# A change to a kernel

A Trainium2 kernel in raw Bass. Each change is traced through the code before it is run; then its result is given, and at the end why.

## The inputs

The reference program's inputs, by name, type and shape:

~~~text
x: float32 [8, 512, 256]
ctx_1024: float32 [8, 512, 256]
mask_1x1xSxS2_bk0: bool [1, 1, 512, 512]
L0_attn_Wq_down: float32 [256, 1024]
L0_attn_Wk_down: float32 [256, 1024]
L0_attn_Wv_down: float32 [256, 1024]
L0_attn_Wq_up_c: float32 [64, 8]
L0_attn_Wq_up_e: float32 [64, 8]
L0_attn_Wk_up_c: float32 [64, 8]
L0_attn_Wk_up_e: float32 [64, 8]
L0_attn_Wv_up: float32 [64, 16]
L0_attn_Wc: float32 [256, 256]
L0_xattn_w_q: float32 [256, 256]
L0_xattn_b_q: float32 [256]
L0_xattn_w_k: float32 [256, 256]
L0_xattn_b_k: float32 [256]
L0_xattn_w_v: float32 [256, 256]
L0_xattn_b_v: float32 [256]
L0_xattn_w_o: float32 [256, 256]
L0_xattn_b_o: float32 [256]
L0_ffn_router_w: float32 [256, 8]
L0_ffn_router_b: float32 [8]
L0_ffn_w1: float32 [8, 256, 1024]
L0_ffn_b1: float32 [8, 1024]
L0_ffn_w2: float32 [8, 1024, 256]
L0_ffn_b2: float32 [8, 256]
~~~

## The kernel

This version passes the check below. Parts that the changes do not touch are left out, as marked.

~~~python
import concourse.bass as bass
from concourse import mybir
from contextlib import ExitStack
F32 = mybir.dt.float32
F32R = mybir.dt.float32r
BF16 = mybir.dt.bfloat16
I32 = mybir.dt.int32
U8 = mybir.dt.uint8
ALU = mybir.AluOpType
ACT = mybir.ActivationFunctionType
AX = mybir.AxisListType
P = 128
B, S, C = 8, 512, 256
H, DH = 16, 16
LAT = 64
TT = S // P
KT = C // P
GROUPS, GH = 4, 4
PAIRS = H // 2
TURNS = 2 * B
NG = TURNS * GROUPS
SPAN = 16 * GROUPS
KEY_ROW = 3
SHIFT_ROW = 63
P1_ROWS = 63
ST_ROWS = 64
VW = DH + 1
VROW = H * VW + 16
BIG = float(2 ** 30)
EPS = 1e-5
E_N, DFF, CAP = 8, 1024, 512
NT = B * TT
NTOK = B * S
ROW = C + E_N
AHEAD = 13
ORDER = {"pv": 0, "st": 1, "p1": 2}
M_KINDS = ("xt", "qk", "v", "mt", "og", "ot", "y", "xt3", "lg", "bo")
def is_cross(t):
    return t >= B
def turned_by_vector(s):
    return s[0] == "qk" and s[1] == 0 and s[3] == 1
def pooled(s):
    return s[0] == "qk" and (not is_cross(s[1]) or s[2] == 0) and not turned_by_vector(s)
def high_first(s):
    return s[0] in ("xt", "ot") or (s[0] == "qk" and is_cross(s[1]) and s[2] == 1) or by_scalar(s)
def by_scalar(s):
    return s[0] == "xt3" or (s[0] == "v" and (is_cross(s[1]) or s[1] == 0)) or (s[0] == "qk" and is_cross(s[1]) and s[2] == 0)
def second_reader(s):
    return high_first(s) and not by_scalar(s)
def program():
    at = {}
    def put(u, *step):
        at.setdefault(u, []).append(step)
# ... lines 54 to 70 left out
        far, near, own, after = (SPAN * (t + i) for i in (-2, -1, 0, 1))
# ... lines 72 to 104 left out
    base = SPAN * (B - 2)
# ... lines 106 to 119 left out
def ordinals(steps, of):
    place = {}
    for s in steps:
        if of(s):
            place[s] = len(place)
    return place
STEPS = program()
M = ordinals(STEPS, lambda s: s[0] in M_KINDS)
BY_M = sorted(M, key=M.get)
HI = ordinals(STEPS, high_first)
FREED = ordinals([s[1:] if s[0] == "rest" else s for s in STEPS if not (s[0] in M_KINDS and second_reader(s))],
                 lambda s: s[0] in M_KINDS and not by_scalar(s))
PO = ordinals(STEPS, pooled)
def attention(nc, x_in, x1, x_out, table, dram, ident, identb, logits):
    ctx = ExitStack()
    with ctx:
        def sb(n, shape, dt):
            return ctx.enter_context(nc.sbuf_tensor(n, shape, dt))
        def sem(n):
            return ctx.enter_context(nc.semaphore(n))
# ... lines 140 to 181 left out
        zero = sb("zero", [P, 1], F32)
# ... lines 183 to 197 left out
        ps_p1 = ctx.enter_context(nc.psum_tensor("ps_p1", [P, 3, S], F32))
        ps_st = ctx.enter_context(nc.psum_tensor("ps_st", [P, 2, S], F32))
        ps_o = ctx.enter_context(nc.psum_tensor("ps_o", [P, S], F32))
        ps_m = ctx.enter_context(nc.psum_tensor("ps_m", [P, 2, S], F32))
# ... lines 202 to 256 left out
        STACK_DMAS = 12
        MASK_LINKS = 9
        x_v = [a.rearrange("(b t p) c -> b p t c", b=B, p=P) for a in (x_in, x1, x_out, table)]
        key_dram = nc.dram_tensor("key_mask", [1, S], F32).ap()
        def width(g, kt):
            return 0 if is_cross(g // GROUPS) else kt * P
        def keys_of(g, qt):
            return S if is_cross(g // GROUPS) else (qt + 1) * P
        def p1_tile(n):
            return n % 2, n // 2 % TT, n // 8
        def evicted(engine, s):
            if by_scalar(s):
                engine.wait_ge(h_done, HI[s] + 1)
            else:
                engine.wait_ge(m_free, FREED[s] + 1)
        def rope_of(s):
            return rope2 if PO[s] in (1, 3, 5) else rope
        def m_bank(s):
            return ps_m[:, M[s] % 2, :]
        turned = [ps_st[:, 0, :], ps_st[:, 1, :], ps_o[:, :]]
        def head_order(w):
            return w.rearrange("p (r d j) -> p r d j", r=2, d=DH)
        def head_from(bank):
            return bank.rearrange("p (j r d) -> p r d j", r=2, d=DH)
# ... lines 281 to 283 left out
            def xload(t):
                if t > 0:
                    sp.wait_ge(xn_ready, t)
                if is_cross(t):
                    sp.wait_ge(stored, 16 * (t - B + 1))
                sp.dma_start(xin[:, :, :], x_v[t // B][t % B]).then_inc(x_loaded, 16)
# ... lines 290 to 399 left out
            def link(ins):
                chain[0] += 1
                ins.then_inc(pool_chain, 1)
                pool.wait_ge(pool_chain, chain[0])
            def deviation(i):
                v, y, a = (lnw[:, i, k, :] for k in range(3))
                link(nc.gpsimd.tensor_scalar(out=v, in0=mv[:, i, :, 1], scalar1=1.0, scalar2=EPS, op0=ALU.mult, op1=ALU.add))
                link(nc.gpsimd.tensor_tensor(out=y, in0=v, in1=half_neg[:, :], op=ALU.pow))
                link(nc.gpsimd.tensor_tensor(out=a, in0=y, in1=y, op=ALU.mult))
                link(nc.gpsimd.tensor_tensor(out=a, in0=a, in1=v, op=ALU.mult))
                link(nc.gpsimd.tensor_scalar(out=a, in0=a, scalar1=-0.5, scalar2=1.5, op0=ALU.mult, op1=ALU.add))
                link(nc.gpsimd.tensor_tensor(out=y, in0=y, in1=a, op=ALU.mult))
            def normalize(x, i, done):
                for t in range(TT):
                    last = nc.gpsimd.tensor_scalar(out=xn[:, t, :], in0=x[:, t, :], scalar1=mv[:, i, t, 0:1],
                                                   scalar2=lnw[:, i, 1, t:t + 1], op0=ALU.subtract, op1=ALU.mult)
                last.then_inc(done, 1)
            def split(hi, lo, src, done):
                link(nc.gpsimd.tensor_scalar(out=hi, in0=src, scalar1=1.0, scalar2=0.0, op0=ALU.mult, op1=ALU.add))
                nc.gpsimd.tensor_tensor(out=lo, in0=src, in1=hi.bitcast(F32), op=ALU.subtract).then_inc(done, 1)
# ... lines 420 to 506 left out
            def fold(i):
                pe.wait_ge(down_loaded[i], 16)
                for half in range(2):
                    for j in range(4):
                        pair = 4 * half + j
                        last = nc.tensor.matmul(ps_p1[32 * j:32 * j + 32, i, half * C:(half + 1) * C], up[:, i, :],
                                                down[i][:, pair * C:(pair + 1) * C], start=True, stop=True)
                last.then_inc(prep_mm, 1)
            def turn_weights(i):
                pe.wait_ge(prep_raw, i + 1)
                for ct in range(KT):
                    for half in range(2):
                        at = ct * C + half * P
                        last = nc.tensor.transpose(turned[i][:, at:at + P], folded[i][:, half * C + ct * P:half * C + ct * P + P], ident[:, :])
                last.then_inc(prep_turned, 1)
            def three(out, w, wsl, x_h, x_l, xsl, x_first):
                n = 0
                for kt in range(KT):
                    for wp, xp in ((0, x_h), (0, x_l), (1, x_h)):
                        a, c = w(wp, kt)[:, wsl], xp[:, kt, xsl]
                        last = nc.tensor.matmul(out, c if x_first else a, a if x_first else c,
                                                start=(n == 0), stop=(n == 3 * KT - 1))
                        n += 1
                return last
            def keep_busy(bank, n):
                for _ in range(n):
                    nc.tensor.matmul(bank, identb[:, :], lower_t[:, 0, :], start=True, stop=True)
# ... lines 534 to 712 left out
            def clear(buf):
                for rows, value, done in ((kst, zero, kst_zero), (qst, unit, qst_ones)):
                    for half in range(2):
                        nc.scalar.activation(rows[:, buf, 4 * half:4 * half + 4, :], value[:, :].unsqueeze(2).to_broadcast([P, 4, S]),
                                             ACT.Copy).then_inc(done, 1)
            def raw(i):
                act.wait_ge(prep_mm, i + 1)
                nc.scalar.activation(folded[i], ps_p1[:, i, :], ACT.Copy).then_inc(prep_raw, 1)
            def high_qk(i):
                act.wait_ge(prep_turned, i + 1)
                for ct in range(KT):
                    last = nc.scalar.activation(head_order(wqk[:, 0, i, ct, :]), head_from(turned[i][:, ct * C:(ct + 1) * C]), ACT.Copy)
                last.then_inc(prep_hi, 1)
# ... lines 726 to 807 left out
        def _(dve):
            chain = [0]
            def link(ins):
                chain[0] += 1
                ins.then_inc(dve_chain, 1)
                dve.wait_ge(dve_chain, chain[0])
            links = [0]
            def mask_link(ins, waits=True):
                links[0] += 1
                ins.then_inc(mask_chain, 1)
                if waits:
                    dve.wait_ge(mask_chain, links[0])
            def run(steps):
                for s in steps:
# ... lines 822 to 923 left out
                    elif kind == "lg":
                        at = (s[1] - B) * TT + 2 * s[2]
                        nc.vector.tensor_tensor(out=logits[:, at:at + 2, :], in0=bank[:, 0:2 * E_N].rearrange("p (t e) -> p t e", e=E_N),
                                                in1=rb[:, :].unsqueeze(1).to_broadcast([P, 2, E_N]), op=ALU.add).then_inc(m_free, 1)
                    elif kind == "mt":
                        if s[1] > 0:
# ... lines 930 to 952 left out
            def low_qk(i):
                dve.wait_ge(prep_hi, i + 1)
                for ct in range(KT):
                    last = nc.vector.tensor_tensor(out=head_order(wqk[:, 1, i, ct, :]), in0=head_from(turned[i][:, ct * C:(ct + 1) * C]),
                                                   in1=head_order(wqk[:, 0, i, ct, :]).bitcast(F32), op=ALU.subtract)
                last.then_inc(prep_lo, 1)
# ... lines 959 to 982 left out
            nc.vector.tensor_tensor(out=wv[:, 1, :, :], in0=turned[2].rearrange("p (a c) -> p a c", a=KT),
                                    in1=wv[:, 0, :, :].bitcast(F32), op=ALU.subtract).then_inc(prep_lo, 1)
            run(STEPS[second:third])
            dve.wait_ge(small_loaded, 80)
            run(STEPS[third:fourth])
            dve.wait_ge(prep_hi, 4)
            nc.vector.tensor_tensor(out=wo[:, 1, :, :], in0=wc_raw.rearrange("p (a c) -> p a c", a=KT),
                                    in1=wo[:, 0, :, :].bitcast(F32), op=ALU.subtract).then_inc(prep_lo, 1)
            dve.wait_ge(mask_mm, 3)
            mask_link(nc.vector.tensor_copy(key_mask, ps_o[0:1, :]), False)
            run(STEPS[fourth:])
def mixture(nc, out, table, logits, dram, ident, identb):
    ctx = ExitStack()
    with ctx:
        def sb(n, shape, dt):
            return ctx.enter_context(nc.sbuf_tensor(f"moe_{n}", shape, dt))
        def sem(n):
            return ctx.enter_context(nc.semaphore(f"moe_{n}"))
        FT = DFF // P
        CT = CAP // P
        HI, LO = 32, 16
        HIGH, LOW, HALF = 8, 7, 0.5
        top = sb("top", [P, NT], F32)
        tot = sb("tot", [P, NT], F32)
        score = sb("score", [P, 2, P], F32)
        ge = sb("ge", [P, 2, 2, P], BF16)
        bits = sb("bits", [P, 2, P], I32)
# ... lines 1010 to 1031 left out
        place_hi = sb("place_hi", [P, E_N, NT], I32)
        place_lo = sb("place_lo", [P, E_N, NT], I32)
        one = sb("one", [P, P], F32)
        before = sb("before", [P, P], BF16)
        own_row = sb("own_row", [P, E_N], BF16)
        same = sb("same", [P, P], BF16)
        same_before = sb("same_before", [P, P], BF16)
        spread = sb("spread", [HI, P], F32)
        quarter = sb("quarter", [P, 4], F32)
        iota = sb("iota", [P, HI], I32)
        tile_no = sb("tile_no", [P, NT], I32)
        part_no = sb("part_no", [P, 1], F32)
        part_i = sb("part_i", [P, 1], I32)
        hot_hi = sb("hot_hi", [P, 2, NT, HI], BF16)
        hot_lo = sb("hot_lo", [P, 2, NT, LO], BF16)
        hot_id = sb("hot_id", [P, 2, NT, 2, LO], BF16)
        id_part = sb("id_part", [HI, 2, LO], F32)
        id_tok = sb("id_tok", [HI, 2, LO], F32)
        id_wide = sb("id_wide", [P, 2, LO], F32)
        ids = sb("ids", [P, E_N, CT], I32)
        w1r = sb("w1r", [P, 2, KT, DFF], F32)
        w2r = sb("w2r", [P, 2, FT, C], F32)
        w1 = sb("w1", [P, 2, 2, KT, DFF], F32R)
        w2 = sb("w2", [P, 2, 2, FT, C], F32R)
        b1 = sb("b1", [P, E_N, FT], F32)
        b2 = sb("b2", [P, E_N, C], F32)
        tok = sb("tok", [P, 2, CT, ROW], F32)
        tok_h = sb("tok_h", [P, 2, KT, CAP], F32R)
        tok_l = sb("tok_l", [P, 2, KT, CAP], F32R)
# ... lines 1061 to 1064 left out
        own = sb("own", [P, 2, CT], F32)
        ps_a = ctx.enter_context(nc.psum_tensor("moe_ps_a", [P, 2, S], F32))
        ps_h = ctx.enter_context(nc.psum_tensor("moe_ps_h", [P, 2, S], F32))
        ps_y = ctx.enter_context(nc.psum_tensor("moe_ps_y", [P, CT, S], F32))
# ... lines 1069 to 1081 left out
        score_turned = sem("score_turned")
        sums_ready = sem("sums_ready")
        begins_ready = sem("begins_ready")
        rank_ready = sem("rank_ready")
        place_turned = sem("place_turned")
        hot_ready = sem("hot_ready")
        id_sum = sem("id_sum")
        id_ready = sem("id_ready")
        id_spread = sem("id_spread")
        ids_ready = sem("ids_ready")
        gathers_begun = sem("gathers_begun")
        first_rows = [sem(f"first_rows_{c}") for c in range(CT)]
        gathered = [sem(f"gathered_{q}") for q in range(2)]
        w_loaded = [sem(f"w_loaded_{q}") for q in range(2)]
        w_high = sem("w_high")
        w_low = sem("w_low")
        t_ready = sem("t_ready")
        own_kept = sem("own_kept")
        t_high = sem("t_high")
        t_free = sem("t_free")
        g_ready = sem("g_ready")
        relu_done = sem("relu_done")
        hid_high = sem("hid_high")
        hid_low = sem("hid_low")
# ... lines 1106 to 1109 left out
        def hid(buf, e, ft):
            if e == E_N - 1 and ft >= 4:
                term = 0 if buf is hid_h else 1
                return w1[:, (e + 1) % 2, term, (ft - 4) // 2, (ft - 4) % 2 * CAP:((ft - 4) % 2 + 1) * CAP]
            return buf[:, (e * FT + ft) % 4, :]
        block = ctx.enter_context(nc.Block())
        @block.sync
        def _(sp):
            sp.dma_start(b1[:, :, :], dram["b1"]).then_inc(in_loaded, 16)
            sp.dma_start(b2[:, :, :], dram["b2"].partition_broadcast(P)).then_inc(in_loaded, 16)
            def weights(e):
                q = e % 2
                if e >= 2:
                    sp.wait_ge(w_high, 4 * (e - 1))
                    sp.wait_ge(w_low, 4 * (e - 1))
                sp.dma_start(w1r[:, q, :, :], dram["w1"][e].rearrange("(k p) f -> p k f", p=P)).then_inc(w_loaded[q], 16)
                sp.dma_start(w2r[:, q, :, :], dram["w2"][e].rearrange("(k p) f -> p k f", p=P)).then_inc(w_loaded[q], 16)
            weights(0)
# ... lines 1128 to 1131 left out
            for e in range(2, E_N):
                weights(e)
            sp.wait_ge(scattered, 16 * CT * E_N)
        @block.gpsimd
        def _(pool):
            n = 0
            for op in (
                lambda: nc.gpsimd.memset(one[:, :], 1.0),
                lambda: nc.gpsimd.memset(before[:, :], 1.0),
                lambda: nc.gpsimd.affine_select(out=before[:, :], in_=before[:, :], compare_op=ALU.is_gt, fill=0.0,
                                                base=0, pattern=[[1, P]], channel_multiplier=-1),
                lambda: nc.gpsimd.iota(iota[:, :], pattern=[[1, HI]], base=0, channel_multiplier=0),
                lambda: nc.gpsimd.iota(tile_no[:, :], pattern=[[1, NT]], base=0, channel_multiplier=0),
                lambda: nc.gpsimd.iota(part_i[:, :], pattern=[[1, 1]], base=0, channel_multiplier=1),
                lambda: nc.gpsimd.tensor_copy(part_no[:, :], part_i[:, :]),
                lambda: nc.gpsimd.memset(spread[:, :], 0.0),
                lambda: nc.gpsimd.affine_select(out=spread[:, :].rearrange("h (k j) -> h k j", j=4), in_=spread[:, :].rearrange("h (k j) -> h k j", j=4),
                                                compare_op=ALU.not_equal, fill=1.0, base=0, pattern=[[-1, HI], [0, 4]], channel_multiplier=1),
            ):
                n += 1
                op().then_inc(pool_chain, 1)
                pool.wait_ge(pool_chain, n)
            pool.sem_inc(consts, 1)
            def gather(e):
                q = e % 2
                pool.wait_ge(ids_ready, e + 1)
                if e >= 2:
                    pool.wait_ge(t_ready, KT * (e - 1))
                    pool.wait_ge(own_kept, e - 1)
                for c in range(CT):
                    nc.gpsimd.indirect_dma_start(out=tok[:, q, c, :], out_offset=None, in_=table[:, :],
                                                 in_offset=bass.IndirectOffsetOnAxis(ap=ids[:, e, c:c + 1], axis=0)
                                                 ).then_inc(gathered[q] if e > 0 else first_rows[c], 16)
            def scatter(e):
                if e > 0:
                    pool.wait_ge(scattered, 16 * CT * e)
                for c in range(CT):
                    pool.wait_ge(weighted, CT * e + (c + 1))
                    nc.gpsimd.indirect_dma_start(out=out[:, :], out_offset=bass.IndirectOffsetOnAxis(ap=ids[:, e, c:c + 1], axis=0),
                                                 in_=part[:, e % 2, c, :], in_offset=None, compute_op=ALU.add).then_inc(scattered, 16)
            pool.wait_ge(scores_stored, 16)
            gather(0)
# ... lines 1174 to 1180 left out
        def _(pe):
# ... lines 1182 to 1186 left out
            for k in range(HIGH + LOW):
# ... lines 1188 to 1192 left out
                pe.wait_ge(cnt_ready, k + 1)
                nc.tensor.matmul(ps_h[:, 0, 1:3], same[:, :], cnt[:, :], start=True, stop=True).then_inc(cnt_sum, 1)
            pe.wait_ge(sums_ready, 1)
            nc.tensor.matmul(ps_h[:, 1, 0:4], same_before[:, :], sums[:, :, :].rearrange("p k h -> p (k h)"), start=True, stop=False)
# ... lines 1197 to 1202 left out
            for h in range(2):
                last = nc.tensor.transpose(ps_a[:, 1, h * P:(h + 1) * P], rank[:, h, :], ident[:, :])
            last.then_inc(place_turned, 1)
            pe.wait_ge(consts, 1)
            def list_ids(e):
                q = e % 2
                pe.wait_ge(hot_ready, e + 1)
                if e > 0:
                    pe.wait_ge(ids_ready, e)
                if e >= 2:
                    pe.wait_ge(t_free, KT * (e - 1))
                for t in range(NT):
                    last = nc.tensor.matmul(ps_a[0:HI, 0, 0:2 * LO], hot_hi[:, q, t, :], hot_id[:, q, t, :, :].rearrange("p a b -> p (a b)"),
                                            start=(t == 0), stop=(t == NT - 1))
                last.then_inc(id_sum, 1)
            def spread_ids(e):
                pe.wait_ge(id_ready, e + 1)
                nc.tensor.matmul(ps_a[:, 0, 64:64 + LO], spread[:, :], id_tok[:, e % 2, :], start=True, stop=True).then_inc(id_spread, 1)
            def turn_first_tokens():
                pe.wait_ge(ids_ready, 2)
                for c in range(CT):
                    pe.wait_ge(first_rows[c], 16)
                    for k in range(KT):
                        last = nc.tensor.transpose(ps_a[:, k, c * P:(c + 1) * P], tok[:, 0, c, k * P:(k + 1) * P], ident[:, :])
                        if c == CT - 1:
                            last.then_inc(t_ready, 1)
            def turn_tokens(e, k):
                q = e % 2
                pe.wait_ge(gathered[q], 16 * CT * (e // 2 + q))
                if k == 0:
                    pe.wait_ge(ids_ready, min(e + 2, E_N))
                pe.wait_ge(t_free, KT * (e - 1) + k + 1)
                for c in range(CT):
                    last = nc.tensor.transpose(ps_a[:, k, c * P:(c + 1) * P], tok[:, q, c, k * P:(k + 1) * P], ident[:, :])
                last.then_inc(t_ready, 1)
            def hidden(e, ft):
                q, i = e % 2, e * FT + ft
                if i >= 2:
                    pe.wait_ge(relu_done, i - 1)
                    pe.wait_ge(hid_high, i - 1)
                n = 0
                for k in range(KT):
                    if ft == 0:
                        pe.wait_ge(t_free, KT * e + k + 1)
                    for wp, xp in ((0, tok_h), (0, tok_l), (1, tok_h)):
                        last = nc.tensor.matmul(ps_h[:, i % 2, :], w1[:, q, wp, k, ft * P:(ft + 1) * P], xp[:, q, k, :],
                                                start=(n == 0), stop=(n == 3 * KT - 1))
                        n += 1
                last.then_inc(g_ready, 1)
            def result(e, ft):
                q, i = e % 2, e * FT + ft
                pe.wait_ge(hid_low, i + 1)
                if ft == 0 and e > 0:
                    pe.wait_ge(weighted, CT * e)
                for c in range(CT):
                    at = slice(c * P, (c + 1) * P)
                    for n, (xp, wp) in enumerate(((hid_h, 0), (hid_h, 1), (hid_l, 0))):
                        last = nc.tensor.matmul(ps_y[:, c, 0:C], hid(xp, e, ft)[:, at], w2[:, q, wp, ft, :],
                                                start=(ft == 0 and n == 0), stop=(ft == FT - 1 and n == 2))
                last.then_inc(y_ready, 1)
            def last_results():
                e = E_N - 1
                q = e % 2
                pe.wait_ge(weighted, CT * e)
                for c in range(CT):
                    at = slice(c * P, (c + 1) * P)
# ... lines 1269 to 1275 left out
            def keep_busy(n):
                for _ in range(n):
                    nc.tensor.matmul(ps_y[:, CT - 1, :], same[:, :], above[:, :, :].rearrange("p h k -> p (h k)").bitcast(BF16),
                                     start=True, stop=True)
            list_ids(0)
            spread_ids(0)
            keep_busy(9)
            list_ids(1)
            spread_ids(1)
            turn_first_tokens()
            keep_busy(2)
            for e in range(E_N - 1):
                pe.wait_ge(w_low, 4 * e + 2)
                for ft in range(FT):
                    hidden(e, ft)
                    if ft == 2:
                        pe.wait_ge(w_low, 4 * e + 4)
                    if ft >= 2:
                        result(e, ft - 2)
                    if e + 2 < E_N and ft == 2:
                        list_ids(e + 2)
# ... lines 1297 to 1301 left out
                result(e, FT - 1)
            pe.wait_ge(w_low, 4 * E_N)
            for ft in range(FT):
                hidden(E_N - 1, ft)
            last_results()
        @block.scalar
        def _(act):
# ... lines 1309 to 1315 left out
            def high_w(e, part):
                q = e % 2
                if part == 0:
                    act.wait_ge(w_loaded[q], 32 * (e // 2 + 1))
                    if e >= 2:
                        act.wait_ge(y_ready, FT * (e - 1))
                if part < 2:
                    nc.scalar.activation(w1[:, q, 0, part, :], w1r[:, q, part, :], ACT.Copy).then_inc(w_high, 1)
                else:
                    at = slice((part - 2) * FT // 2, (part - 1) * FT // 2)
                    nc.scalar.activation(w2[:, q, 0, at, :], w2r[:, q, at, :], ACT.Copy).then_inc(w_high, 1)
            def high_tokens(e, k):
                act.wait_ge(t_ready, KT * e + (k + 1))
                nc.scalar.activation(tok_h[:, e % 2, k, :], ps_a[:, k, :], ACT.Copy).then_inc(t_high, 1)
            for part in range(4):
                high_w(0, part)
            act.wait_ge(in_loaded, 32)
            for k in range(KT):
                high_tokens(0, k)
            for e in range(E_N):
                for ft in range(FT):
                    i = e * FT + ft
                    act.wait_ge(g_ready, i + 1)
                    if i >= 2:
                        act.wait_ge(hid_low, i - 1)
                    nc.scalar.activation(relu[:, i % 2, :], ps_h[:, i % 2, :], ACT.Relu, bias=b1[:, e, ft:ft + 1]).then_inc(relu_done, 1)
                    if i >= 4:
                        act.wait_ge(y_ready, min(i - 3, (E_N - 1) * FT))
                    nc.scalar.activation(hid(hid_h, e, ft), ps_h[:, i % 2, :], ACT.Relu, bias=b1[:, e, ft:ft + 1]).then_inc(hid_high, 1)
                    if e + 1 < E_N and 1 <= ft <= 4:
                        high_w(e + 1, ft - 1)
# ... lines 1347 to 1349 left out
        def _(dve):
            n = [0]
            def link(ins):
                n[0] += 1
                ins.then_inc(dve_chain, 1)
                dve.wait_ge(dve_chain, n[0])
            link(nc.vector.tensor_reduce(top[:, :], logits[:, :, :], AX.X, ALU.max))
            nc.vector.tensor_tensor(out=logits[:, :, :], in0=logits[:, :, :], in1=top[:, :].unsqueeze(2).to_broadcast([P, NT, E_N]),
                                    op=ALU.subtract).then_inc(exp_in, 1)
            with nc.allow_low_precision("zeros and ones"):
                link(nc.vector.tensor_reduce(own_row[:, :], identb[:, :].rearrange("p (t e) -> p e t", e=E_N), AX.X, ALU.max))
            link(nc.vector.tensor_copy(same[:, :].rearrange("p (t e) -> p t e", e=E_N), own_row[:, :].unsqueeze(1).to_broadcast([P, P // E_N, E_N])))
            nc.vector.memset(half_all[:, :], float(NT * P // 2 // (P // E_N)))
            nc.vector.tensor_scalar(out=same_half[:, :], in0=same[:, :], scalar1=-HALF, scalar2=None, op0=ALU.mult).then_inc(same_ready, 1)
            dve.wait_ge(exp_out, 1)
            link(nc.vector.tensor_reduce(tot[:, :], logits[:, :, :], AX.X, ALU.add))
# ... lines 1366 to 1421 left out
                        last = nc.vector.tensor_scalar(out=flags[:, h, :], in0=score[:, h, :], scalar1=limit, scalar2=0.0,
                                                       op0=op, op1=ALU.add, accum_out=sums[:, i, h:h + 1])
            dve.wait_ge(consts, 1)
            link(last)
            link(nc.vector.tensor_tensor(out=same_before[:, :], in0=same[:, :], in1=before[:, :], op=ALU.mult))
            dve.sem_inc(sums_ready, 1)
            link(nc.vector.tensor_reduce(quarter[:, :], ident[:, :].rearrange("p (k j) -> p j k", j=4), AX.X, ALU.max))
            dve.wait_ge(begins_ready, 1)
            nc.vector.tensor_scalar(out=need[:, :], in0=ps_h[:, 0, 0:1], scalar1=-1.0, scalar2=float(CAP), op0=ALU.mult, op1=ALU.add)
            link(nc.vector.tensor_copy(begins[:, :, :], ps_h[:, 1, 0:4].rearrange("p (k h) -> p k h", k=2)))
            for i, (up, flags) in enumerate(((up_tied, tied), (up_above, above))):
                for h in range(2):
                    last = nc.vector.tensor_tensor_scan(out=up[:, h, :], data0=one[:, :], data1=flags[:, h, :],
# ... lines 1435 to 1443 left out
            def places(some):
                link(nc.vector.tensor_scalar(out=place[:, some, :], in0=ps_a[:, 1, 0:2 * P].rearrange("p (t e) -> p e t", e=E_N)[:, some, :],
                                             scalar1=-1.0, scalar2=None, op0=ALU.add))
                link(nc.vector.tensor_scalar(out=place_hi[:, some, :], in0=place[:, some, :], scalar1=4, scalar2=None, op0=ALU.arith_shift_right))
                link(nc.vector.tensor_scalar(out=place_lo[:, some, :], in0=place[:, some, :], scalar1=LO - 1, scalar2=None, op0=ALU.bitwise_and))
            places(slice(0, 1))
            def one_hots(e):
                q = e % 2
                if e >= 2:
                    dve.wait_ge(id_sum, e - 1)
                hi, lo = (v[:, e, :].unsqueeze(2) for v in (place_hi, place_lo))
                nc.vector.tensor_tensor(out=hot_hi[:, q, :, :], in0=hi.to_broadcast([P, NT, HI]),
                                        in1=iota[:, :].unsqueeze(1).to_broadcast([P, NT, HI]), op=ALU.is_equal)
                link(nc.vector.tensor_tensor(out=hot_lo[:, q, :, :], in0=lo.to_broadcast([P, NT, LO]),
                                             in1=iota[:, 0:LO].unsqueeze(1).to_broadcast([P, NT, LO]), op=ALU.is_equal))
                nc.vector.tensor_tensor(out=hot_id[:, q, :, 0, :], in0=hot_lo[:, q, :, :],
                                        in1=tile_no[:, :].unsqueeze(2).to_broadcast([P, NT, LO]), op=ALU.mult)
                nc.vector.tensor_scalar(out=hot_id[:, q, :, 1, :], in0=hot_lo[:, q, :, :], scalar1=part_no[:, 0:1], scalar2=None,
                                        op0=ALU.mult).then_inc(hot_ready, 1)
            def take_ids(e):
                q = e % 2
                dve.wait_ge(id_sum, e + 1)
                link(nc.vector.tensor_copy(id_part[:, q, :], ps_a[0:HI, 0, LO:2 * LO]))
                nc.vector.scalar_tensor_tensor(out=id_tok[:, q, :], in0=ps_a[0:HI, 0, 0:LO], scalar=float(P), in1=id_part[:, q, :],
                                               op0=ALU.mult, op1=ALU.add).then_inc(id_ready, 1)
            def column_ids(e):
                q = e % 2
                dve.wait_ge(id_spread, e + 1)
                link(nc.vector.tensor_tensor(out=id_wide[:, q, :].rearrange("p (j c) -> p j c", j=4),
                                             in0=ps_a[:, 0, 64:64 + LO].rearrange("p (j c) -> p j c", j=4),
                                             in1=quarter[:, :].unsqueeze(2).to_broadcast([P, 4, 4]), op=ALU.mult))
                with nc.allow_low_precision("one of four is not zero"):
                    nc.vector.tensor_reduce(ids[:, e, :], id_wide[:, q, :].rearrange("p (j c) -> p c j", j=4), AX.X,
                                            ALU.add).then_inc(ids_ready, 1)
            def low_w(e, part):
                q = e % 2
                dve.wait_ge(w_high, 4 * e + part + 1)
                if part < 2:
                    out_, raw, hi = w1[:, q, 1, part, :], w1r[:, q, part, :], w1[:, q, 0, part, :]
                else:
                    at = slice((part - 2) * FT // 2, (part - 1) * FT // 2)
                    out_, raw, hi = w2[:, q, 1, at, :], w2r[:, q, at, :], w2[:, q, 0, at, :]
                nc.vector.tensor_tensor(out=out_, in0=raw, in1=hi.bitcast(F32), op=ALU.subtract).then_inc(w_low, 1)
            def low_tokens(e, k):
                dve.wait_ge(t_high, KT * e + (k + 1))
                if k == 0:
                    nc.vector.tensor_copy(own[:, e % 2, :], tok[:, e % 2, :, C + e]).then_inc(own_kept, 1)
                nc.vector.tensor_tensor(out=tok_l[:, e % 2, k, :], in0=ps_a[:, k, :], in1=tok_h[:, e % 2, k, :].bitcast(F32),
                                        op=ALU.subtract).then_inc(t_free, 1)
            def weigh_bias(e, c):
                if c == 0:
                    dve.wait_ge(own_kept, e + 1)
                    if e >= 2:
                        dve.wait_ge(scattered, 16 * CT * (e - 1))
                last = nc.vector.tensor_scalar(out=part[:, e % 2, c, :], in0=b2[:, e, :], scalar1=own[:, e % 2, c:c + 1],
                                               scalar2=None, op0=ALU.mult)
                if c == CT - 1:
                    link(last)
            dve.wait_ge(in_loaded, 32)
            one_hots(0)
            take_ids(0)
            column_ids(0)
            places(slice(1, E_N))
            one_hots(1)
            take_ids(1)
            column_ids(1)
            dve.wait_ge(gathers_begun, 1)
            for half in range(2):
                low_w(0, half)
            for k in range(KT):
                low_tokens(0, k)
            for half in range(2, 4):
                low_w(0, half)
            for e in range(E_N):
                for ft in range(FT):
                    i = e * FT + ft
                    dve.wait_ge(relu_done, i + 1)
                    dve.wait_ge(hid_high, i + 1)
                    nc.vector.tensor_tensor(out=hid(hid_l, e, ft), in0=relu[:, i % 2, :], in1=hid(hid_h, e, ft).bitcast(F32),
                                            op=ALU.subtract).then_inc(hid_low, 1)
                    if e == 0 and ft == 0:
                        one_hots(2)
# ... lines 1526 to 1550 left out
    def arr(k):
        return np.asarray(inputs[k])
    def stack_order(w):
        v = w.reshape(w.shape[:-1] + (PAIRS, 2, DH))
        n = v.ndim
        return v.transpose(tuple(range(n - 3)) + (n - 2, n - 1, n - 3)).reshape(w.shape)
# ... lines 1557 to 1580 left out
def decoder_layer(nc, dram, out):
    with ExitStack() as ctx:
        ident = ctx.enter_context(nc.sbuf_tensor("ident", [P, P], F32))
        identb = ctx.enter_context(nc.sbuf_tensor("identb", [P, P], BF16))
        logits = ctx.enter_context(nc.sbuf_tensor("logits", [P, NT, E_N], F32))
        made = ctx.enter_context(nc.semaphore("ident_made"))
        with nc.Block() as block:
            @block.gpsimd
            def _(pool):
                nc.gpsimd.memset(ident[:, :], 0.0).then_inc(made, 1)
                nc.gpsimd.memset(identb[:, :], 0.0).then_inc(made, 1)
                pool.wait_ge(made, 2)
                for t in (ident, identb):
                    nc.gpsimd.affine_select(out=t[:, :], in_=t[:, :], compare_op=ALU.not_equal, fill=1.0, base=0,
                                            pattern=[[-1, P]], channel_multiplier=1).then_inc(made, 1)
                pool.wait_ge(made, 4)
        x1 = nc.dram_tensor("x_after_self", [NTOK, C], F32).ap()
        table = nc.dram_tensor("rows_with_scores", [NTOK, ROW], F32).ap()
        attention(nc, dram["x"], x1, out, table, dram, ident, identb, logits)
        mixture(nc, out, table, logits, dram, ident, identb)
def kernel(**inputs):
# ... lines 1602 to 1606 left out
    for name, a in layout(inputs).items():
        arrays[f"in_{name}_dram"] = a
        dram[name] = nc.dram_tensor(f"in_{name}_dram", a.shape, mybir.dt.from_np(a.dtype), kind="ExternalInput").ap()
    out = nc.dram_tensor("out_dram", [NTOK, C], F32, kind="ExternalOutput").ap()
# ... lines 1611 to 1614 left out
~~~

## The check

Each version is built for the chip and then run in the instruction-level simulator with its race detector on. The run must end, and the outputs must be finite and agree with the reference within bounds. A version can fail by a data race, a semaphore race, a deadlock, NaN or inf, wrong values, a read of memory that it has not written, or a refusal by the build. The simulator fills memory that was never written with NaN and refuses most reads of bytes that still belong to an earlier tile. The race detector takes semaphore waits and drains, with what follows from them, as order. Queue order serves between TensorE's matmuls and transposes, except in the row-tile case below; on another engine it does not order a compute instruction's write after an earlier compute instruction's read, whatever the distance. It also counts as data races, when nothing orders them, two engines on one PSUM bank and 32-partition quadrant, reads included; two matmuls from different row tiles of one tiling mode into one bank and quadrant; and two Pool instructions in which different Q7 cores both read or both write the same 16 partitions, the cores being counted from each operand's start partition. A wait on an engine's compute instruction covers its earlier compute instructions. Most reads of SBUF or PSUM bytes last written under another tensor's name are refused, padding included.

## Change 1, to the kernel above

~~~diff
--- before.py
+++ after.py
@@ -1000,7 +1000,7 @@
             return ctx.enter_context(nc.semaphore(f"moe_{n}"))
         FT = DFF // P
         CT = CAP // P
-        HI, LO = 32, 16
+        HI, LO, LT = 32, 16, 4
         HIGH, LOW, HALF = 8, 7, 0.5
         top = sb("top", [P, NT], F32)
         tot = sb("tot", [P, NT], F32)
@@ -1036,8 +1036,8 @@
         own_row = sb("own_row", [P, E_N], BF16)
         same = sb("same", [P, P], BF16)
         same_before = sb("same_before", [P, P], BF16)
-        spread = sb("spread", [HI, P], F32)
-        quarter = sb("quarter", [P, 4], F32)
+        spread = sb("spread", [P, LT, P], BF16)
+        quarter = sb("quarter", [P, 2, 4], F32)
         iota = sb("iota", [P, HI], I32)
         tile_no = sb("tile_no", [P, NT], I32)
         part_no = sb("part_no", [P, 1], F32)
@@ -1045,9 +1045,8 @@
         hot_hi = sb("hot_hi", [P, 2, NT, HI], BF16)
         hot_lo = sb("hot_lo", [P, 2, NT, LO], BF16)
         hot_id = sb("hot_id", [P, 2, NT, 2, LO], BF16)
-        id_part = sb("id_part", [HI, 2, LO], F32)
-        id_tok = sb("id_tok", [HI, 2, LO], F32)
-        id_wide = sb("id_wide", [P, 2, LO], F32)
+        id_tok = sb("id_tok", [P, 2, LT, 2 * LO], BF16)
+        id_wide = sb("id_wide", [P, 2, 2 * LO], F32)
         ids = sb("ids", [P, E_N, CT], I32)
         w1r = sb("w1r", [P, 2, KT, DFF], F32)
         w2r = sb("w2r", [P, 2, FT, C], F32)
@@ -1085,6 +1084,9 @@
         rank_ready = sem("rank_ready")
         place_turned = sem("place_turned")
         hot_ready = sem("hot_ready")
+        lo_first = sem("lo_first")
+        part_first = sem("part_first")
+        hot_half = sem("hot_half")
         id_sum = sem("id_sum")
         id_ready = sem("id_ready")
         id_spread = sem("id_spread")
@@ -1096,6 +1098,9 @@
         w_high = sem("w_high")
         w_low = sem("w_low")
         t_ready = sem("t_ready")
+        turned_half = sem("turned_half")
+        high_half = sem("high_half")
+        low_half = sem("low_half")
         own_kept = sem("own_kept")
         t_high = sem("t_high")
         t_free = sem("t_free")
@@ -1144,9 +1149,10 @@
                 lambda: nc.gpsimd.iota(tile_no[:, :], pattern=[[1, NT]], base=0, channel_multiplier=0),
                 lambda: nc.gpsimd.iota(part_i[:, :], pattern=[[1, 1]], base=0, channel_multiplier=1),
                 lambda: nc.gpsimd.tensor_copy(part_no[:, :], part_i[:, :]),
-                lambda: nc.gpsimd.memset(spread[:, :], 0.0),
-                lambda: nc.gpsimd.affine_select(out=spread[:, :].rearrange("h (k j) -> h k j", j=4), in_=spread[:, :].rearrange("h (k j) -> h k j", j=4),
-                                                compare_op=ALU.not_equal, fill=1.0, base=0, pattern=[[-1, HI], [0, 4]], channel_multiplier=1),
+                lambda: nc.gpsimd.memset(spread[:, :, :], 0.0),
+                lambda: nc.gpsimd.affine_select(out=spread[:, :, :].rearrange("h b (k j) -> h (b k) j", j=4),
+                                                in_=spread[:, :, :].rearrange("h b (k j) -> h (b k) j", j=4),
+                                                compare_op=ALU.not_equal, fill=1.0, base=0, pattern=[[-1, LT * HI], [0, 4]], channel_multiplier=1),
             ):
                 n += 1
                 op().then_inc(pool_chain, 1)
@@ -1206,24 +1212,35 @@
             pe.wait_ge(consts, 1)
             def list_ids(e):
                 q = e % 2
-                pe.wait_ge(hot_ready, e + 1)
+                if e == 0:
+                    pe.wait_ge(part_first, 1)
+                    pe.wait_ge(hot_half, 1)
+                else:
+                    pe.wait_ge(hot_ready, e + 1)
                 if e > 0:
                     pe.wait_ge(ids_ready, e)
                 if e >= 2:
                     pe.wait_ge(t_free, KT * (e - 1))
-                for t in range(NT):
-                    last = nc.tensor.matmul(ps_a[0:HI, 0, 0:2 * LO], hot_hi[:, q, t, :], hot_id[:, q, t, :, :].rearrange("p a b -> p (a b)"),
-                                            start=(t == 0), stop=(t == NT - 1))
+                for t in range(0, NT, LT):
+                    if e == 0 and t == NT // 2:
+                        pe.wait_ge(hot_ready, 1)
+                    last = nc.tensor.matmul(ps_a[:, 0, 0:P], hot_hi[:, q, t:t + LT, :].rearrange("p t h -> p (t h)"),
+                                            hot_id[:, q, t:t + LT, :, :].rearrange("p t a b -> p (t a b)"),
+                                            start=(t == 0), stop=(t == NT - LT))
                 last.then_inc(id_sum, 1)
             def spread_ids(e):
                 pe.wait_ge(id_ready, e + 1)
-                nc.tensor.matmul(ps_a[:, 0, 64:64 + LO], spread[:, :], id_tok[:, e % 2, :], start=True, stop=True).then_inc(id_spread, 1)
+                for b in range(LT):
+                    last = nc.tensor.matmul(ps_a[:, 0, P:P + 2 * LO], spread[:, b, :], id_tok[:, e % 2, b, :], start=(b == 0), stop=(b == LT - 1))
+                last.then_inc(id_spread, 1)
             def turn_first_tokens():
                 pe.wait_ge(ids_ready, 2)
                 for c in range(CT):
                     pe.wait_ge(first_rows[c], 16)
                     for k in range(KT):
                         last = nc.tensor.transpose(ps_a[:, k, c * P:(c + 1) * P], tok[:, 0, c, k * P:(k + 1) * P], ident[:, :])
+                        if c == CT // 2 - 1:
+                            last.then_inc(turned_half, 1)
                         if c == CT - 1:
                             last.then_inc(t_ready, 1)
             def turn_tokens(e, k):
@@ -1249,6 +1266,30 @@
                                                 start=(n == 0), stop=(n == 3 * KT - 1))
                         n += 1
                 last.then_inc(g_ready, 1)
+            def first_hidden():
+                for half in range(2):
+                    at = slice(half * CAP // 2, (half + 1) * CAP // 2)
+                    for ft in range(2):
+                        n = 0
+                        for wp, xp in ((0, tok_h), (1, tok_h), (0, tok_l)):
+                            for k in range(KT):
+                                if half == 0 and ft == 0:
+                                    if xp is tok_l:
+                                        pe.wait_ge(low_half, k + 1)
+                                    else:
+                                        pe.wait_ge(high_half, k + 1)
+                                    if wp == 1:
+                                        pe.wait_ge(w_low, k + 1)
+                                if half == 1 and ft == 0:
+                                    if xp is tok_l:
+                                        pe.wait_ge(t_free, k + 1)
+                                    else:
+                                        pe.wait_ge(t_high, k + 1)
+                                last = nc.tensor.matmul(ps_h[:, ft, at], w1[:, 0, wp, k, ft * P:(ft + 1) * P], xp[:, 0, k, at],
+                                                        start=(n == 0), stop=(n == 3 * KT - 1))
+                                n += 1
+                        if half == 1:
+                            last.then_inc(g_ready, 1)
             def result(e, ft):
                 q, i = e % 2, e * FT + ft
                 pe.wait_ge(hid_low, i + 1)
@@ -1284,10 +1325,14 @@
             spread_ids(1)
             turn_first_tokens()
             keep_busy(2)
+            pe.wait_ge(w_high, 2)
+            first_hidden()
             for e in range(E_N - 1):
-                pe.wait_ge(w_low, 4 * e + 2)
+                if e > 0:
+                    pe.wait_ge(w_low, 4 * e + 2)
                 for ft in range(FT):
-                    hidden(e, ft)
+                    if e > 0 or ft >= 2:
+                        hidden(e, ft)
                     if ft == 2:
                         pe.wait_ge(w_low, 4 * e + 4)
                     if ft >= 2:
@@ -1330,8 +1375,14 @@
             for part in range(4):
                 high_w(0, part)
             act.wait_ge(in_loaded, 32)
+            act.wait_ge(lo_first, 1)
+            nc.scalar.activation(hot_id[:, 0, :, 1, :], hot_lo[:, 0, :, :], ACT.Copy, scale=part_no[:, 0:1]).then_inc(part_first, 1)
             for k in range(KT):
-                high_tokens(0, k)
+                act.wait_ge(turned_half, k + 1)
+                nc.scalar.activation(tok_h[:, 0, k, 0:CAP // 2], ps_a[:, k, 0:CAP // 2], ACT.Copy).then_inc(high_half, 1)
+            for k in range(KT):
+                act.wait_ge(t_ready, k + 1)
+                nc.scalar.activation(tok_h[:, 0, k, CAP // 2:CAP], ps_a[:, k, CAP // 2:CAP], ACT.Copy).then_inc(t_high, 1)
             for e in range(E_N):
                 for ft in range(FT):
                     i = e * FT + ft
@@ -1425,7 +1476,8 @@
             link(last)
             link(nc.vector.tensor_tensor(out=same_before[:, :], in0=same[:, :], in1=before[:, :], op=ALU.mult))
             dve.sem_inc(sums_ready, 1)
-            link(nc.vector.tensor_reduce(quarter[:, :], ident[:, :].rearrange("p (k j) -> p j k", j=4), AX.X, ALU.max))
+            link(nc.vector.tensor_reduce(quarter[:, 1, :], ident[:, :].rearrange("p (k j) -> p j k", j=4), AX.X, ALU.max))
+            nc.vector.tensor_scalar(out=quarter[:, 0, :], in0=quarter[:, 1, :], scalar1=float(P), scalar2=None, op0=ALU.mult)
             dve.wait_ge(begins_ready, 1)
             nc.vector.tensor_scalar(out=need[:, :], in0=ps_h[:, 0, 0:1], scalar1=-1.0, scalar2=float(CAP), op0=ALU.mult, op1=ALU.add)
             link(nc.vector.tensor_copy(begins[:, :, :], ps_h[:, 1, 0:4].rearrange("p (k h) -> p k h", k=2)))
@@ -1460,20 +1512,29 @@
                                         in1=tile_no[:, :].unsqueeze(2).to_broadcast([P, NT, LO]), op=ALU.mult)
                 nc.vector.tensor_scalar(out=hot_id[:, q, :, 1, :], in0=hot_lo[:, q, :, :], scalar1=part_no[:, 0:1], scalar2=None,
                                         op0=ALU.mult).then_inc(hot_ready, 1)
+            def first_one_hots():
+                hi, lo = (v[:, 0, :].unsqueeze(2) for v in (place_hi, place_lo))
+                nc.vector.tensor_tensor(out=hot_lo[:, 0, :, :], in0=lo.to_broadcast([P, NT, LO]),
+                                        in1=iota[:, 0:LO].unsqueeze(1).to_broadcast([P, NT, LO]), op=ALU.is_equal).then_inc(lo_first, 1)
+                dve.wait_ge(lo_first, 1)
+                nc.vector.tensor_tensor(out=hot_id[:, 0, :, 0, :], in0=hot_lo[:, 0, :, :],
+                                        in1=tile_no[:, :].unsqueeze(2).to_broadcast([P, NT, LO]), op=ALU.mult)
+                for half, done in enumerate((hot_half, hot_ready)):
+                    at = slice(half * NT // 2, (half + 1) * NT // 2)
+                    nc.vector.tensor_tensor(out=hot_hi[:, 0, at, :], in0=hi[:, at, :].to_broadcast([P, NT // 2, HI]),
+                                            in1=iota[:, :].unsqueeze(1).to_broadcast([P, NT // 2, HI]), op=ALU.is_equal).then_inc(done, 1)
             def take_ids(e):
                 q = e % 2
                 dve.wait_ge(id_sum, e + 1)
-                link(nc.vector.tensor_copy(id_part[:, q, :], ps_a[0:HI, 0, LO:2 * LO]))
-                nc.vector.scalar_tensor_tensor(out=id_tok[:, q, :], in0=ps_a[0:HI, 0, 0:LO], scalar=float(P), in1=id_part[:, q, :],
-                                               op0=ALU.mult, op1=ALU.add).then_inc(id_ready, 1)
+                nc.vector.tensor_copy(id_tok[:, q, :, :], ps_a[:, 0, 0:P].rearrange("p (b a) -> p b a", b=LT)).then_inc(id_ready, 1)
             def column_ids(e):
                 q = e % 2
                 dve.wait_ge(id_spread, e + 1)
-                link(nc.vector.tensor_tensor(out=id_wide[:, q, :].rearrange("p (j c) -> p j c", j=4),
-                                             in0=ps_a[:, 0, 64:64 + LO].rearrange("p (j c) -> p j c", j=4),
-                                             in1=quarter[:, :].unsqueeze(2).to_broadcast([P, 4, 4]), op=ALU.mult))
-                with nc.allow_low_precision("one of four is not zero"):
-                    nc.vector.tensor_reduce(ids[:, e, :], id_wide[:, q, :].rearrange("p (j c) -> p c j", j=4), AX.X,
+                link(nc.vector.tensor_tensor(out=id_wide[:, q, :].rearrange("p (j c) -> p j c", j=8),
+                                             in0=ps_a[:, 0, P:P + 2 * LO].rearrange("p (j c) -> p j c", j=8),
+                                             in1=quarter[:, :, :].rearrange("p a j -> p (a j)").unsqueeze(2).to_broadcast([P, 8, 4]), op=ALU.mult))
+                with nc.allow_low_precision("a tile's number times 128 and a row's number in it"):
+                    nc.vector.tensor_reduce(ids[:, e, :], id_wide[:, q, :].rearrange("p (j c) -> p c j", j=8), AX.X,
                                             ALU.add).then_inc(ids_ready, 1)
             def low_w(e, part):
                 q = e % 2
@@ -1500,7 +1561,7 @@
                 if c == CT - 1:
                     link(last)
             dve.wait_ge(in_loaded, 32)
-            one_hots(0)
+            first_one_hots()
             take_ids(0)
             column_ids(0)
             places(slice(1, E_N))
@@ -1511,7 +1572,14 @@
             for half in range(2):
                 low_w(0, half)
             for k in range(KT):
-                low_tokens(0, k)
+                dve.wait_ge(high_half, k + 1)
+                nc.vector.tensor_tensor(out=tok_l[:, 0, k, 0:CAP // 2], in0=ps_a[:, k, 0:CAP // 2], in1=tok_h[:, 0, k, 0:CAP // 2].bitcast(F32),
+                                        op=ALU.subtract).then_inc(low_half, 1)
+            for k in range(KT):
+                dve.wait_ge(t_high, k + 1)
+                nc.vector.tensor_tensor(out=tok_l[:, 0, k, CAP // 2:CAP], in0=ps_a[:, k, CAP // 2:CAP], in1=tok_h[:, 0, k, CAP // 2:CAP].bitcast(F32),
+                                        op=ALU.subtract).then_inc(t_free, 1)
+            nc.vector.tensor_copy(own[:, 0, :], tok[:, 0, :, C]).then_inc(own_kept, 1)
             for half in range(2, 4):
                 low_w(0, half)
             for e in range(E_N):
~~~

### Trace

1. The hunks in order.
- `HI, LO, LT = 32, 16, 4`. `spread` becomes [128,4,128] BF16, `quarter` [128,2,4], `id_tok` [128,2,4,32] BF16, `id_wide` [128,2,32]; `id_part` goes.
- New semaphores: `lo_first`, `part_first`, `hot_half`, `turned_half`, `high_half`, `low_half`.
- Pool: `memset` and `affine_select` over the new `spread`.
- PE `list_ids`: 8 matmuls into `ps_a[:, 0, 0:128]`. `spread_ids`: 4 matmuls into `ps_a[:, 0, 128:160]`.
- PE `turn_first_tokens`: an increment of `turned_half` after column block 1. New `first_hidden`, with `hidden(0,0)` and `hidden(0,1)` removed.
- ACT: a `hot_id` part product, then token copies in halves of 256 columns.
- DVE: `quarter[:, 0]`, `first_one_hots`, `take_ids`, `column_ids`, half subtractions, `own` copy moved last.

2. `spread`. The view "h b (k j) -> h (b k) j" has 128 groups of 4, and the predicate partition - (b k) fills 1 where the partition equals 32b+k. So `spread[:, b, :]` selects partitions 32b..32b+31. Both Pool steps are linked by `pool.wait_ge(pool_chain, n)`, and PE waits `consts`. Written before read.

3. `list_ids` values. For t=0,4,..,28 the stationary operand is 4×32=128 columns and the moving operand 4×32=128. Diagonal blocks hold the wanted sums, and off-diagonal blocks hold mixtures. Do the mixtures reach a result? `spread_ids` pairs `spread[:, b, :]` with `id_tok[:, q, b, :]`, so only partitions 32b.. with column block b survive. Wanted entries are tile numbers ≤31 and row numbers ≤127, exact in BF16. Mixtures are finite and meet zeros. The last t is 28 = NT-LT, so `stop` matches.

4. `column_ids`. 32 columns are split as j=8 groups of 4: groups 0-3 are tile number (a=0), groups 4-7 the row. `quarter[:, 0]` carries 128×mask, `quarter[:, 1]` the mask. The sum over eight is 128·tile+row. The unlinked write of `quarter[:, 0]` is followed by `link(nc.vector.tensor_copy(begins...` before any use, and a wait on an engine's compute instruction covers its earlier compute instructions. Closed.

5. `first_one_hots`. DVE writes `hot_lo` and increments `lo_first`; ACT waits 1 and writes `hot_id[:, 0, :, 1, :]`, while DVE writes index 0 of the same axis: disjoint bytes. `part_no` is Pool's, and DVE waited `consts` earlier, so ACT inherits the order through `lo_first`. PE waits `part_first` 1 and `hot_half` 1 before t=0, and `hot_ready` 1 at t=16. `hot_half` covers tiles 0..15 of `hot_hi` and, being later on DVE, the index-0 product. Later `one_hots(2)` waits `id_sum` 1. Sound.

6. Does ACT block ahead of `part_first`? It first runs `high_w(0, 0..3)`, needing `w_loaded[0]` ≥32 from `weights(0)`, then `in_loaded`, then `lo_first` from DVE, which waits only `in_loaded` before it. No cycle appears.

7. `turn_first_tokens`, by hand. c=0: transposes into bank k=0 and k=1 of `ps_a`, columns 0:128. c=1: columns 128:256, k=0 gives `turned_half`=1, k=1 gives 2. Then c=2: `pe.wait_ge(first_rows[c], 16)` and transposes into `ps_a[:, 0, 256:384]`, then `ps_a[:, 1, 256:384]`; c=3 follows, raising `t_ready`.
ACT meanwhile does `act.wait_ge(turned_half, k + 1)` and reads `ps_a[:, k, 0:CAP // 2]`. With [P,2,512] FP32, each k is one 2048-byte bank, so columns 0:256 and 256:512 share it on all four quadrants.

8. What orders the ACT read of bank 0 against the PE writes at c=2 and c=3? PE between c=1 and c=2 waits only on `first_rows[2]`, raised by Pool's gather. `gather(0)` waits `ids_ready` 1 and nothing from ACT. PE waits `high_half` only later, in `first_hidden`. ACT's wait of 1 or 2 on `turned_half` does not cover c=2 or c=3. So the read and the writes are unordered. The Trainium skill's PSUM page says a TensorE write and a ScalarE read on one bank × quadrant collide even at disjoint columns. The previous `high_tokens(0, k)` waited `t_ready`, after all four blocks. This is a fault found on the printed lines.

9. More of the same kind. DVE's first-half subtraction for k waits `high_half` k+1 and reads `ps_a[:, k, 0:256]`. It can also meet PE at c=2/c=3, and ACT's second-half read of bank k, which waits only `t_ready`. For k=0, ACT reads columns 256:512 with no wait on `low_half`: two readers of one bank, also counted.

10. `first_hidden`. Half 0 of ft=0 waits `high_half` 1,2, `w_low` 1,2 and `low_half` 1,2; half 1 waits `t_high` and `t_free`. `ps_h[:, ft, at]` is read by ACT only after `g_ready` 1 and 2, raised in half 1. Half 1's `start` clears the bank's bits, but half 0 of that bank has finished accumulating, so its data stays. `w_high` 2 is waited first. The next call is `hidden(0, 2)` with i=2, `relu_done` ≥1. Counts agree.

11. `w_low` 1,2 come from DVE `low_w(0, 0..1)`, before the token halves. DVE second halves wait `t_high`, which ACT raises from `t_ready`, which PE raises before `first_hidden`. No deadlock. The `own` copy reads all four blocks of `tok` after the `t_high` 2 wait, ordered through `t_ready` after every `first_rows`.

12. Weighing. Indices, values, counts and operand types hold. The PSUM accesses of steps 7-9 have no ordering wait, and a detector that works from waits should report them on any schedule. The first met should be ScalarE's copy of `ps_a[:, 0, 0:256]` beside TensorE's transpose into columns 256:384 of the same bank. The forecast is a data race of the bank-conflict kind, before any output is compared.

Verdict before the run: it fails with a data race (chance of passing: 4 in 100).

### Result

The version failed with a data race.

~~~text
PsumBankConflict: PSUM bank conflict (core 0): Activation READ(moe_ps_a) and the earlier PE WRITE(moe_ps_a) both use PSUM bank 0, partitions 0-31, and nothing orders them: the earlier instruction is PE instruction #5089 and engine Activation is only synchronized with PE instructions through #5085.
Prior Instruction I-23641 :  PE Matmult wait:S[moe_first_rows_3]>=16 out=[dt.float32@moe_ps_a_set+384:[[1024, 128], [1, 128]]] in=[dt.float32@ident_set:[[128, 128], [1, 128]], dt.float32@moe_tok_set+792:[[2112, 128], [1, 128]]] start_tensor_calc=True stop_tensor_calc=True is_transpose=True tile_size=(128, 128) tile_position=(0, 0)  update:S[moe_t_ready]++1
Current Instruction I-25277 : ACT Activation wait:S[moe_turned_half]>=1 out=[dt.float32r@moe_tok_h_set:[[2048, 128], [1, 256]]] in=[dt.float32@moe_ps_a_set:[[1024, 128], [1, 256]], 0, 1, 0] func=ActivationFunctionType.Copy  update:S[moe_high_half]++1
~~~

## Trying a fix

Steps 7 and 8 found it: PE #5089 is the `c=3`, `k=0` transpose at column 384, while `turned_half>=1` covers only #5085, the `c=1`, `k=0` transpose. A bank per half, with waits for both `k`, keeps the overlap and also closes step 9's pairs.

~~~diff
--- before.py
+++ after.py
@@ -1239,5 +1239,6 @@
                     pe.wait_ge(first_rows[c], 16)
                     for k in range(KT):
-                        last = nc.tensor.transpose(ps_a[:, k, c * P:(c + 1) * P], tok[:, 0, c, k * P:(k + 1) * P], ident[:, :])
+                        at = k * CAP // 2 + c % (CT // 2) * P
+                        last = nc.tensor.transpose(ps_a[:, c // (CT // 2), at:at + P], tok[:, 0, c, k * P:(k + 1) * P], ident[:, :])
                         if c == CT // 2 - 1:
                             last.then_inc(turned_half, 1)
@@ -1379,9 +1380,9 @@
             nc.scalar.activation(hot_id[:, 0, :, 1, :], hot_lo[:, 0, :, :], ACT.Copy, scale=part_no[:, 0:1]).then_inc(part_first, 1)
             for k in range(KT):
-                act.wait_ge(turned_half, k + 1)
-                nc.scalar.activation(tok_h[:, 0, k, 0:CAP // 2], ps_a[:, k, 0:CAP // 2], ACT.Copy).then_inc(high_half, 1)
+                act.wait_ge(turned_half, KT)
+                nc.scalar.activation(tok_h[:, 0, k, 0:CAP // 2], ps_a[:, 0, k * CAP // 2:(k + 1) * CAP // 2], ACT.Copy).then_inc(high_half, 1)
             for k in range(KT):
-                act.wait_ge(t_ready, k + 1)
-                nc.scalar.activation(tok_h[:, 0, k, CAP // 2:CAP], ps_a[:, k, CAP // 2:CAP], ACT.Copy).then_inc(t_high, 1)
+                act.wait_ge(t_ready, KT)
+                nc.scalar.activation(tok_h[:, 0, k, CAP // 2:CAP], ps_a[:, 1, k * CAP // 2:(k + 1) * CAP // 2], ACT.Copy).then_inc(t_high, 1)
             for e in range(E_N):
                 for ft in range(FT):
@@ -1573,10 +1574,10 @@
                 low_w(0, half)
             for k in range(KT):
-                dve.wait_ge(high_half, k + 1)
-                nc.vector.tensor_tensor(out=tok_l[:, 0, k, 0:CAP // 2], in0=ps_a[:, k, 0:CAP // 2], in1=tok_h[:, 0, k, 0:CAP // 2].bitcast(F32),
+                dve.wait_ge(high_half, KT)
+                nc.vector.tensor_tensor(out=tok_l[:, 0, k, 0:CAP // 2], in0=ps_a[:, 0, k * CAP // 2:(k + 1) * CAP // 2], in1=tok_h[:, 0, k, 0:CAP // 2].bitcast(F32),
                                         op=ALU.subtract).then_inc(low_half, 1)
             for k in range(KT):
-                dve.wait_ge(t_high, k + 1)
-                nc.vector.tensor_tensor(out=tok_l[:, 0, k, CAP // 2:CAP], in0=ps_a[:, k, CAP // 2:CAP], in1=tok_h[:, 0, k, CAP // 2:CAP].bitcast(F32),
+                dve.wait_ge(t_high, KT)
+                nc.vector.tensor_tensor(out=tok_l[:, 0, k, CAP // 2:CAP], in0=ps_a[:, 1, k * CAP // 2:(k + 1) * CAP // 2], in1=tok_h[:, 0, k, CAP // 2:CAP].bitcast(F32),
                                         op=ALU.subtract).then_inc(t_free, 1)
             nc.vector.tensor_copy(own[:, 0, :], tok[:, 0, :, C]).then_inc(own_kept, 1)
~~~

Bank 0 holds the first half and bank 1 the second, so TensorE fills bank 1 while ScalarE and then VectorE read bank 0. Each reader waits for the previous engine's two instructions on that bank. Both `k` fit in 512 columns, and no semaphore total changes. `t_free` of 2 still releases both banks to the next expert. A later fault hidden by the first, in the new one-hots or a left-out caller, is the remaining risk; a pass is likely. Chance of passing: 88 in 100.

The patched version passed the check.

The run confirms that a bank per half, with waits of `KT`, removes the race; it was not run on a chip. The patch cures the fault and keeps TensorE's overlap with the first half. ScalarE's second `k` no longer overlaps VectorE's first. "covers only #5085": it covers PE through #5085. "two instructions" is false for TensorE, which makes four transposes per bank. Holding `c=2` for the readers would cost the overlap.

## Why change 1 failed

The rule, against any two engines on one bank and 32-partition quadrant with nothing ordering them, is in the check's text and the PSUM page; disjoint columns do not help. The kernel before the change waited `t_ready`, which was raised at c = 3 for that k, after the last write to its bank.

A run on a chip would be harmed where the accesses overlap: the PSUM page gives `PSUM_COLLISION`, status 1004 and wrong read data. Not run there.

The trace in hindsight. The forecast was right. Steps 7 and 8 decided it. Step 12 guessed "columns 256:384"; the reported write is the c = 3 one, columns 384:512, though the c = 2 write is equally unordered. Step 6 is false in "waits only `in_loaded` before it": VectorE also passes `exp_out`, `consts` and `begins_ready`; the absence of a cycle there leans partly on left-out lines. The result confirms the ScalarE against TensorE conflict only. Step 9's conflicts were not reported; they follow from the same rule, and the patched version has none, since the two halves lie in different banks and VectorE waits for both of ScalarE's copies out of a bank before it reads that bank.

To carry over. When a wait on a whole PSUM tile is split so that a reader starts on part of it, check that every other engine's remaining accesses, reads included, land in another bank or quadrant or are ordered against that reader by waits, since disjoint columns of one bank can still collide.
